# A change to a kernel

A Trainium2 kernel in raw Bass. Each change is traced through the code before it is run; then its result is given, and at the end why.

## The inputs

From the reference program:

~~~python
kernel_name = 'mk_adaln_ffn_d1_seqx_r4_ede8f9'
_drawn_inputs = setup_inputs
def setup_inputs(seed: int=0):
    np.random.seed(seed)
    _w = jnp.asarray
    def _rec_inputs():
        import jax
        import jax.numpy as jnp
        _rk = jax.random.key(seed)
        x = -0.000125 + 0.9999 * jax.random.normal(jax.random.fold_in(_rk, 1), (32, 256, 256), jnp.float32)
        _lenS = 256 - jax.random.randint(jax.random.fold_in(_rk, 7), (32,), 0, max(1, 256 // 4) + 1, jnp.int32)
        _lenS2 = 256 - jax.random.randint(jax.random.fold_in(_rk, 8), (32,), 0, max(1, 256 // 4) + 1, jnp.int32)
        cond_1024 = 0.00513981 + 1.0024 * jax.random.normal(jax.random.fold_in(_rk, 11), (32, 256), jnp.float32)
        return (x, cond_1024)
    x, cond_1024 = _rec_inputs()
    def _L0_cond_setup():
        import jax, jax.numpy as jnp
        import numpy as np
        IN_FEATURES = 256
        OUT_FEATURES = 256
        BATCH = 32
        SEQ = 256
        EPS = 1e-08
        key = jax.random.key(seed)
        k1, k2, k3 = jax.random.split(key, 3)
        Efou = jax.random.normal(k1, (BATCH, SEQ, IN_FEATURES), dtype=jnp.float32)
        y = jax.random.normal(k2, (BATCH, IN_FEATURES), dtype=jnp.float32)
        weight = jax.random.normal(k3, (IN_FEATURES, OUT_FEATURES), dtype=jnp.float32)
        return {'Efou': Efou, 'y': y, 'weight': weight}
    _L0_cond_all = _L0_cond_setup()
    _L0_cond_in = {k: v for k, v in _L0_cond_all.items() if k in ('weight',)}
    del _L0_cond_all
    def _L0_ffn_setup():
        import jax, jax.numpy as jnp
        import numpy as np
        B, S, D = (4, 512, 256)
        EXP = 4
        H = EXP * D
        E = 8
        TOP_K = 2
        key = jax.random.key(seed)
        ks = jax.random.split(key, 8)
        scale1 = 1.0 / np.sqrt(D)
        scale2 = 1.0 / np.sqrt(H)
        x = jax.random.normal(ks[0], (B, S, D), dtype=jnp.float32)
        W1 = jax.random.uniform(ks[1], (E, D, H), jnp.float32, -scale1, scale1)
        b1 = jax.random.uniform(ks[2], (E, H), jnp.float32, -scale1, scale1)
        W2 = jax.random.uniform(ks[3], (E, H, D), jnp.float32, -scale2, scale2)
        b2 = jax.random.uniform(ks[4], (E, D), jnp.float32, -scale2, scale2)
        Wr = jax.random.uniform(ks[5], (D, E), jnp.float32, -scale1, scale1)
        br = jax.random.uniform(ks[6], (E,), jnp.float32, -scale1, scale1)
        return {'input_emb': x, 'W1': W1, 'b1': b1, 'W2': W2, 'b2': b2, 'Wr': Wr, 'br': br}
    _L0_ffn_all = _L0_ffn_setup()
    _L0_ffn_in = {k: v for k, v in _L0_ffn_all.items() if k in ('W1', 'b1', 'W2', 'b2', 'Wr', 'br')}
    del _L0_ffn_all
    return {'x': x, 'cond_1024': cond_1024, 'L0_cond_weight': _L0_cond_in['weight'], 'L0_ffn_W1': _L0_ffn_in['W1'], 'L0_ffn_b1': _L0_ffn_in['b1'], 'L0_ffn_W2': _L0_ffn_in['W2'], 'L0_ffn_b2': _L0_ffn_in['b2'], 'L0_ffn_Wr': _L0_ffn_in['Wr'], 'L0_ffn_br': _L0_ffn_in['br']}
def setup_inputs(seed=0):
    import zlib
    import numpy as np
    out = dict(_drawn_inputs(seed))
    spreads = {}
    factors = {'L0_ffn_b1': 5.447, 'L0_ffn_b2': 4.419}
    for name, (base, spread) in spreads.items():
        noise = np.random.default_rng([zlib.crc32(name.encode()), seed]).standard_normal(out[name].shape)
        drawn = base * np.exp(spread * noise) if base else spread * noise
        out[name] = jnp.asarray(drawn.astype(out[name].dtype))
    for name, factor in factors.items():
        out[name] = (out[name] * factor).astype(out[name].dtype)
    return out
~~~

## The kernel

This version passes the check below. Parts that the changes do not touch are left out, as marked.

~~~python
import concourse.bass as bass
from concourse import mybir
from contextlib import ExitStack
def bass_adaln_moe_ffn(
    nc: bass.Bass,
    x: bass.AP,
    xT: bass.AP,
    condT: bass.AP,
    w: bass.AP,
    wT: bass.AP,
    wr: bass.AP,
    br: bass.AP,
    experts: bass.AP,
    b1: bass.AP,
    b2: bass.AP,
    slot_weight: bass.AP,
    out: bass.AP,
):
    f32 = mybir.dt.float32
    f32r = mybir.dt.float32r
    bf16 = mybir.dt.bfloat16
    i32 = mybir.dt.int32
    ALU = mybir.AluOpType
    ACT = mybir.ActivationFunctionType
    AX = mybir.AxisListType
    ds = bass.ds
    P = 128
    T, D = x.shape
    DC = D // P
    B = condT.shape[2]
    S = T // B
    ST = S // P
    NT = T // P
    E = br.shape[0]
    HC = b1.shape[2]
    NQ = experts.shape[1]
    CQ = HC // NQ
    QW = experts.shape[3]
    W1Q = DC * CQ * P
    TOPK = 2
    Q = (out.shape[0] - T) // P
    TB = Q * P
    MAXB = (TOPK * T + E * (TB - 1)) // TB
    NSC = MAXB * Q
    NJ = -(-T // TB)
    ZW = D + E
    EPS = 1e-8
    LAG = 2
    NHP = 2
    NHX = 4
    U = 8
    XG = 2
    NX = 4
    GT = U * ST
    NG = NT // GT
    NR = 21
    JW = 2 * E * 2
    TG = P // JW
    NTG = NT // TG
    HOT = 4
    INIT = 8
    z_rows = nc.dram_tensor("z_rows", (T + TB, ZW), f32, kind="Internal").ap()
    d_rows = nc.dram_tensor("d_rows", (B, ZW), f32, kind="Internal").ap()
    ctx = ExitStack()
    with ctx:
        def sb(name, shape, dt, stack=ctx):
            return stack.enter_context(nc.sbuf_tensor(name, shape, dt))
        def sem(name):
            return ctx.enter_context(nc.semaphore(name))
# ... lines 70 to 76 left out
        b2_all = sb("b2_all", [P, E, D], f32)
        ident = sb("ident", [P, P], f32)
        zero = sb("zero", [P, ZW], f32)
        raw = [sb(f"raw{k}", [P, QW], f32) for k in range(NQ)]
        cond_sb = sb("cond_sb", [P, DC, B], f32)
        ys = sb("ys", [P, DC, B], f32)
        ys2 = sb("ys2", [P, DC, B], f32)
        w_sb = sb("w_sb", [P, DC, D], f32)
        wT_sb = sb("wT_sb", [P, DC, D], f32)
        w2_sb = sb("w2_sb", [P, DC, D], f32)
        wr_sb = sb("wr_sb", [P, DC, E], f32)
        v = sb("v", [P, DC, B], f32)
        root = sb("root", [P, DC, B], f32)
        exp_tables = sb("exp_tables", [P, 1], f32)
        rough = sb("rough", [P, DC, B], f32)
        fix = sb("fix", [P, DC, B], f32)
        dT = sb("dT", [P, DC, B], f32)
        dwr = sb("dwr", [P, DC, B, E], f32)
        m_all = sb("m_all", [P, 2, DC, B * E], f32r)
        d_sb = sb("d_sb", [B, ZW], f32)
        br_rep = sb("br_rep", [P, E], f32)
        logit = sb("logit", [P, GT, E], f32)
        tie = sb("tie", [P, GT, E], f32)
        top = sb("top", [P, GT], f32)
        inv = sb("inv", [P, GT], f32)
        prob = sb("prob", [P, NT, E], f32)
        first = sb("first", [P, NT, E], f32)
        second = sb("second", [P, NT, E], f32)
        kept = sb("kept", [P, GT, E], f32)
        prefer = sb("prefer", [P, E], f32)
        chosen = sb("chosen", [P, E, NT], bf16)
        before = sb("before", [P, P], bf16)
# ... lines 109 to 131 left out
        z_all = sb("z_all", [P, NT, ZW], f32)
        stage_a = ExitStack()
        d_rep = sb("d_rep", [P, B, ZW], f32, stage_a)
        x_buf = sb("x_buf", [P, U // XG, DC, XG * S], f32, stage_a)
        x_s = [sb(f"x_s{u}", [P, DC, S], f32, stage_a) for u in range(2)]
        x_hi = [sb(f"x_hi{u}", [P, DC, S], f32r, stage_a) for u in range(NX)]
        x_lo = [sb(f"x_lo{u}", [P, DC, S], f32r, stage_a) for u in range(NX)]
        w_m = [sb(f"w_m{u}", [P, 2, DC, ZW], f32r, stage_a) for u in range(2)]
# ... lines 140 to 149 left out
        rank = sb("rank", [P, NT, E], f32, stage_r)
        mine = [sb(f"mine{k}", [P, NT, E], f32, stage_r) for k in range(TOPK)]
        hot = sb("hot", [P, TOPK, NT, 2, E, 2], bf16, stage_r)
# ... lines 153 to 168 left out
        psum = ctx.enter_context(nc.psum_tensor("psum", [P, 8, 512], f32))
        bank = [psum[:, i, :] for i in range(8)]
        d_ps, dr_ps = bank[0], bank[1]
        m_ps = [bank[2 + c] for c in range(DC)]
        z_ps = [psum[:, 4 + ST * u:4 + ST * (u + 1), 0:ZW] for u in range(2)]
        rank_ps, total_ps, table_ps, col_ps = bank[0], bank[1], bank[2], bank[3]
        BG = 512 // P
        part_ps = [bank[4 + i] for i in range(NTG // BG)]
# ... lines 177 to 190 left out
        s_drow = sem("s_drow")
        s_dst = sem("s_dst")
        s_drep = [sem(f"s_drep{g}") for g in range(NG)]
# ... lines 194 to 196 left out
        s_xhi = sem("s_xhi")
        s_xlo = sem("s_xlo")
        s_wm = sem("s_wm")
        s_zps = sem("s_zps")
        s_z = sem("s_z")
        s_route = sem("s_route")
        s_exp = sem("s_exp")
        s_chosen = sem("s_chosen")
        s_routed = sem("s_routed")
        s_zst = sem("s_zst")
        s_init = sem("s_init")
        s_rank = sem("s_rank")
        s_place = sem("s_place")
# ... lines 210 to 226 left out
        s_idxg = sem("s_idxg")
# ... lines 228 to 242 left out
        N_CONST = 17
        N_INPUTS = 4
        N_BIAS = 4
        N_BLOCKS = 4
        def blocks_of(eng):
            eng.wait_ge(s_blocks, N_BLOCKS)
            return eng.value_load(n_blocks[0:1, 0:1], min_val=2, max_val=MAXB)
        def last_of(eng):
            return eng.value_load(n_blocks[0:1, 1:2], min_val=1, max_val=MAXB - 1)
        def expert_of(eng, b):
            return eng.value_load(block_expert[0:1, ds(b, 1)], min_val=0, max_val=E - 1)
        block = ctx.enter_context(nc.Block())
        @block.sync
        def _(sp):
            sp.dma_start(cond_sb[:], condT).then_inc(s_in, 16)
            sp.dma_start(w_sb[:], w.rearrange("(c p) o -> p c o", p=P)).then_inc(s_in, 16)
            sp.dma_start(wT_sb[:], wT.rearrange("(c p) i -> p c i", p=P)).then_inc(s_in, 16)
            sp.dma_start(wr_sb[:], wr.rearrange("(c p) e -> p c e", p=P)).then_inc(s_in, 16)
            for g in range(U // XG):
                sp.dma_start(x_buf[:, g], xT[:, :, g * XG * S:(g + 1) * XG * S]).then_inc(s_x[g], 16)
            def copy_x(i):
                rows = T // INIT
                sp.dma_start(out[ds(i * rows, rows), :], x[ds(i * rows, rows), :]).then_inc(s_init, 16)
            def store_z(g):
                sp.wait_ge(s_routed, g + 1)
                sp.dma_start(z_rows[ds(g * GT * P, GT * P), :].rearrange("(n p) z -> p n z", p=P),
                             z_all[:, ds(g * GT, GT), :]).then_inc(s_zst, 16)
            def load_weights(e, k):
                sp.dma_start(raw[k][:], experts[e, k]).then_inc(s_raw[k], 16)
            def load_x(i):
                for g in range(U // XG):
                    sp.wait_ge(s_xs, ((i - 1) * U + (g + 1) * XG) * DC)
                    sp.dma_start(x_buf[:, g], xT[:, :, ds((i * U + g * XG) * S, XG * S)]).then_inc(s_x[g], 16)
            copy_x(0)
            sp.dma_start(br_rep[:], br.rearrange("(a e) -> a e", a=1).to_broadcast([P, E])).then_inc(s_bias, 16)
            sp.dma_start(weight_j[:], slot_weight).then_inc(s_bias, 16)
            sp.wait_ge(s_drow, 2)
            sp.dma_start(d_rows, d_sb[:]).then_inc(s_dst, 16)
            sp.wait_ge(s_dst, 16)
            def load_d(g):
                sp.dma_start(d_rep[:, g * U:(g + 1) * U, :].rearrange("p b z -> p (b z)"),
                             d_rows[g * U:(g + 1) * U, :].rearrange("(a b) z -> a (b z)", a=1)
                             .to_broadcast([P, U * ZW])).then_inc(s_drep[g], 16)
            for g in range(2):
                load_d(g)
# ... lines 288 to 318 left out
        def _(pool):
# ... lines 320 to 332 left out
            pool.affine_select(out=before[:], in_=before[:], compare_op=ALU.is_ge, fill=1.0, base=0,
                               pattern=[[-1, P]], channel_multiplier=1).then_inc(s_const, 1)
            pool.iota(prefer[:], pattern=[[-1, E]], base=E, channel_multiplier=0, **exact).then_inc(s_const, 1)
            pool.iota(steps[:], pattern=[[TB, NJ]], base=0, channel_multiplier=0, **exact).then_inc(s_const, 1)
            pool.iota(blocks[:], pattern=[[1, MAXB + 1]], base=0, channel_multiplier=0, **exact).then_inc(s_const, 1)
# ... lines 338 to 344 left out
                pool.dma_start(out[T + q * P:T + (q + 1) * P, :], zero[:, 0:D]).then_inc(s_put, 16)
            def x_lo_of(u, b):
                pool.wait_ge(s_xhi, b + 1)
                pool.tensor_tensor(out=x_lo[u % NX][:], in0=x_s[u % 2][:], in1=x_hi[u % NX][:].bitcast(f32),
                                   op=ALU.subtract).then_inc(s_xlo, 1)
            def router_columns(u, b, fresh):
                if not fresh:
                    pool.wait_ge(s_zps, b - 1)
                pool.tensor_copy(w_m[u % 2][:, :, :, D:ZW], m_all[:, :, :, ds(b * E, E)]).then_inc(s_wm, 1)
            pool.wait_ge(s_w, 6 * DC)
            for u in range(U):
# ... lines 356 to 362 left out
            for g in range(NTG):
                pool.tensor_scalar(col_hot[:, g, :], iota_col[:], col_j[:, g:g + 1], weight_j[:, g:g + 1],
                                   ALU.is_equal, ALU.mult).then_inc(s_colhot, 1)
            n = blocks_of(pool)
            pool.wait_ge(s_idx, 2)
            def gather(b, copied, count, constant):
                pool.tensor_copy(idx_get[:], idx_all[:, ds(b * Q, Q)]).then_inc(copied, 1)
                pool.wait_ge(*constant)
                pool.wait_ge(copied, count)
                for q in range(Q):
                    pool.indirect_dma_start(
                        out=z_row[:, q, :], out_offset=None, in_=z_rows,
                        in_offset=bass.IndirectOffsetOnAxis(ap=idx_get[:, q:q + 1], axis=0)).then_inc(s_get, 16)
            def row_free(b):
                pool.wait_ge(s_zt, b + 1)
                pool.wait_ge(s_rnext, b + 1)
            def scatter_add(b):
                pool.tensor_copy(idx_put[:], idx_all[:, ds(b * Q, Q)]).then_inc(s_idxp, 1)
                pool.wait_ge(s_init, INIT * 16)
                pool.wait_ge(s_idxp, b + 1)
                for q in range(Q):
                    pool.indirect_dma_start(
                        out=out, out_offset=bass.IndirectOffsetOnAxis(ap=idx_put[:, q:q + 1], axis=0),
                        in_=y[:, q, :], in_offset=None, compute_op=ALU.add).then_inc(s_put, 16)
            rows_stored = (s_zst, (NG + Q) * 16)
            gather(0, s_idxg0, 1, rows_stored)
            row_free(0)
            gather(1, s_idxg0, 2, rows_stored)
            with pool.Fori(1, n) as b:
                row_free(b)
                gather(b + 1, s_idxg, b, (s_routed, NG))
                pool.wait_ge(s_y, b * Q)
                pool.wait_ge(s_put, b * (16 * Q))
                scatter_add(b - 1)
# ... lines 397 to 404 left out
        def _(act):
            act.wait_ge(s_v, 1)
            act.activation(root[:], v[:], ACT.Sqrt).then_inc(s_root, 1)
            act.activation(exp_tables[:], v[:, 0, 0:1], ACT.Exp).then_inc(s_tables, 1)
            def x_hi_of(u, i, b):
                if u % XG == 0:
                    act.wait_ge(s_x[u // XG], (i + 1) * 16)
                for c in range(DC):
                    act.activation(x_s[u % 2][:, c, :], x_buf[:, u // XG, c, (u % XG) * S:(u % XG + 1) * S],
                                   ACT.Copy, scale=ys[:, c, ds(b, 1)]).then_inc(s_xs, 1)
                act.wait_ge(s_xs, (b + 1) * DC)
                act.activation(x_hi[u % NX][:], x_s[u % 2][:], ACT.Copy).then_inc(s_xhi, 1)
            def softmax_exp(g):
                act.wait_ge(s_route, g * NR + 3)
                act.activation(prob[:, ds(g * GT, GT), :], logit[:], ACT.Exp).then_inc(s_exp, 1)
            act.wait_ge(s_ys, 1)
            for u in range(U):
                if u >= NX:
                    act.wait_ge(s_zps, u - NX + 1)
                if u >= 2:
                    act.wait_ge(s_xlo, u - 1)
                x_hi_of(u, 0, u)
            with act.Fori(1, NG) as i:
                for u in range(U):
                    act.wait_ge(s_zps, i * U + u - NX + 1)
                    act.wait_ge(s_xlo, i * U + u - 1)
                    x_hi_of(u, i, i * U + u)
                    if u == 5:
                        softmax_exp(i - 1)
            softmax_exp(NG - 1)
            for k in range(TOPK):
                act.wait_ge(s_hot, 2 * (k + 1))
                act.activation(hot[:, k, :, 1], hot[:, k, :, 0], ACT.Copy, scale=row_no[:, 0:1]).then_inc(s_hot2, 1)
            act.wait_ge(s_colps, 1)
            act.activation(col_j[:], col_ps[:, 0:NTG], ACT.Copy).then_inc(s_colj, 1)
            for i in range(NTG // BG):
                act.wait_ge(s_part, (i + 1) * BG)
                act.activation(partial[:, i * 512:(i + 1) * 512], part_ps[i], ACT.Copy).then_inc(s_psb, 1)
            n = blocks_of(act)
            act.wait_ge(s_bias, N_BIAS * 16)
            def weights_hi(b, k, e, fresh):
                act.wait_ge(s_raw[k], e * 16 + 16)
                if not fresh:
                    act.wait_ge(s_h2, (b - 1) * HC + (k + 1) * CQ)
                act.activation(w_hi[k][:], raw[k][:], ACT.Copy).then_inc(s_whi, 1)
            def z_hi_of(b, fresh):
                act.wait_ge(s_zt, b + 1)
                if not fresh:
                    act.wait_ge(s_h1, b * HC)
                for c in range(DC):
                    act.activation(z_hi[:, c, :], zt_ps[c][:, 0:TB], ACT.Copy).then_inc(s_zhi, 1)
# ... lines 456 to 486 left out
        def _(dve):
            done = {}
            def step(ins, s):
                done[s.name] = done.get(s.name, 0) + 1
                ins.then_inc(s, 1)
                dve.wait_ge(s, done[s.name])
# ... lines 493 to 512 left out
            dve.tensor_tensor(out=dwr[:], in0=dT[:].unsqueeze(3).to_broadcast([P, DC, B, E]),
                              in1=wr_sb[:].unsqueeze(2).to_broadcast([P, DC, B, E]), op=ALU.mult).then_inc(s_d, 1)
            dve.wait_ge(s_dr, 1)
            dve.wait_ge(s_const, N_CONST)
            for c in range(DC):
                dve.tensor_copy(d_sb[:, c * P:(c + 1) * P], dr_ps[0:B, c * P:(c + 1) * P]).then_inc(s_drow, 1)
            dve.wait_ge(s_m, 1)
            for c in range(DC):
                dve.tensor_copy(m_all[:, 0, c, :], m_ps[c][:, 0:B * E]).then_inc(s_w, 1)
            dve.wait_ge(s_w, 5 * DC)
            for c in range(DC):
                dve.tensor_tensor(out=m_all[:, 1, c, :], in0=m_ps[c][:, 0:B * E],
                                  in1=m_all[:, 0, c, :].bitcast(f32), op=ALU.subtract).then_inc(s_w, 1)
            dve.wait_ge(s_w, 6 * DC)
            def z_of(u, b):
                dve.wait_ge(s_zps, b + 1)
                dve.tensor_tensor(out=z_all[:, ds(b * ST, ST), :], in0=z_ps[u % 2],
                                  in1=d_rep[:, ds(b, 1), :].to_broadcast([P, ST, ZW]), op=ALU.mult).then_inc(s_z, 1)
            def over_e(a):
                return a[:].unsqueeze(2).to_broadcast([P, GT, E])
            def route(u, g):
                tiles = ds(g * GT, GT)
                p_g, first_g, second_g = prob[:, tiles, :], first[:, tiles, :], second[:, tiles, :]
                prefer_g = prefer[:].unsqueeze(1).to_broadcast([P, GT, E])
                def step(n, ins):
                    ins.then_inc(s_route, 1)
                    dve.wait_ge(s_route, g * NR + n)
                if u == 0:
                    dve.wait_ge(s_z, (g + 1) * U)
                    step(1, dve.tensor_tensor(out=logit[:], in0=z_all[:, tiles, D:ZW],
                                              in1=br_rep[:].unsqueeze(1).to_broadcast([P, GT, E]), op=ALU.add))
                    step(2, dve.tensor_reduce(top[:], logit[:], AX.X, ALU.max))
                    step(3, dve.tensor_tensor(out=logit[:], in0=logit[:], in1=over_e(top), op=ALU.subtract))
                if u == 3:
                    dve.wait_ge(s_exp, g + 1)
                    step(4, dve.tensor_reduce(top[:], p_g, AX.X, ALU.add))
                    step(5, dve.reciprocal(inv[:], top[:]))
                    step(6, dve.tensor_tensor(out=p_g, in0=p_g, in1=over_e(inv), op=ALU.mult))
                if u == 4:
                    step(7, dve.tensor_reduce(top[:], p_g, AX.X, ALU.max))
                    step(8, dve.tensor_tensor(out=tie[:], in0=p_g, in1=over_e(top), op=ALU.is_equal))
                    step(9, dve.tensor_tensor(out=tie[:], in0=tie[:], in1=prefer_g, op=ALU.mult))
                    step(10, dve.tensor_reduce(top[:], tie[:], AX.X, ALU.max))
                if u == 5:
                    step(11, dve.tensor_tensor(out=first_g, in0=tie[:], in1=over_e(top), op=ALU.is_equal))
                    step(12, dve.scalar_tensor_tensor(out=logit[:], in0=first_g, scalar=-4.0, in1=p_g,
                                                      op0=ALU.mult, op1=ALU.add))
                    step(13, dve.tensor_reduce(top[:], logit[:], AX.X, ALU.max))
                    step(14, dve.tensor_tensor(out=tie[:], in0=logit[:], in1=over_e(top), op=ALU.is_equal))
                if u == 6:
                    step(15, dve.tensor_tensor(out=tie[:], in0=tie[:], in1=prefer_g, op=ALU.mult))
                    step(16, dve.tensor_reduce(top[:], tie[:], AX.X, ALU.max))
                    step(17, dve.tensor_tensor(out=second_g, in0=tie[:], in1=over_e(top), op=ALU.is_equal))
                    step(18, dve.tensor_tensor(out=tie[:], in0=first_g, in1=second_g, op=ALU.add))
                    dve.tensor_copy(chosen[:, :, tiles].rearrange("p e n -> p n e"), tie[:]).then_inc(s_chosen, 1)
                if u == 7:
                    step(19, dve.tensor_tensor(out=kept[:], in0=p_g, in1=tie[:], op=ALU.mult))
                    step(20, dve.tensor_reduce(top[:], kept[:], AX.X, ALU.add))
                    step(21, dve.reciprocal(inv[:], top[:]))
                    dve.tensor_tensor(out=z_all[:, tiles, D:ZW], in0=kept[:], in1=over_e(inv),
                                      op=ALU.mult).then_inc(s_routed, 1)
            dve.wait_ge(s_drep[0], 16)
            for u in range(U):
                z_of(u, u)
            dve.wait_ge(s_bias, 2 * 16)
            dve.wait_ge(s_drep[1], 16)
            for u in range(U):
                z_of(u, U + u)
                route(u, 0)
            for g in range(2, NG):
                dve.wait_ge(s_drep[g], 16)
            with dve.Fori(2, NG) as i:
                for u in range(U):
                    z_of(u, i * U + u)
                    route(u, i - 1)
            for u in range(U):
                route(u, NG - 1)
            def e_major(a):
                return a[:, 0:E * NT].rearrange("p (e n) -> p e n", e=E)
            def by_tile(a):
                return a[:, 0:E * NT].rearrange("p (e n) -> p n e", e=E)
            dve.wait_ge(s_zps, NT // ST)
            step(dve.memset(seen[:, 0:1], 0.0), s_place)
            dve.wait_ge(s_rank, 2)
# ... lines 597 to 602 left out
            dve.tensor_single_scalar(col_i[:], seen_i[:], P.bit_length() - 1,
                                     op=ALU.logical_shift_right).then_inc(s_place, 1)
            done[s_place.name] += 1
            step(dve.tensor_tensor(out=rank[:], in0=by_tile(rank_ps),
                                   in1=by_tile(rest_i), op=ALU.add), s_place)
            for k, best in enumerate((first, second)):
                step(dve.tensor_tensor(out=mine[k][:], in0=best[:], in1=rank[:], op=ALU.mult), s_place)
                step(dve.tensor_reduce(place[:, k, :], mine[k][:], AX.X, ALU.add), s_place)
            step(dve.tensor_scalar(over[:], place[:], float(P), None, ALU.is_ge), s_place)
            step(dve.scalar_tensor_tensor(out=row[:], in0=over[:], scalar=-float(P), in1=place[:],
                                          op0=ALU.mult, op1=ALU.add), s_place)
            for k, best in enumerate((first, second)):
                dve.tensor_tensor(out=hot[:, k, :, 0, :, 1], in0=best[:],
                                  in1=over[:, k, :].unsqueeze(2).to_broadcast([P, NT, E]), op=ALU.mult).then_inc(s_hot, 1)
                dve.wait_ge(s_hot, 2 * k + 1)
                dve.tensor_tensor(out=hot[:, k, :, 0, :, 0], in0=best[:], in1=hot[:, k, :, 0, :, 1],
                                  op=ALU.subtract).then_inc(s_hot, 1)
            step(dve.tensor_tensor(out=count_e[:], in0=seen[:, 1:E * NT + 1].rearrange("p (e n) -> p e n", e=E)[:, :, NT - 1],
                                   in1=start_e, op=ALU.subtract), s_place)
# ... lines 622 to 626 left out
            dve.tensor_copy(n_blocks[:, 0:1], nb_end[:, E - 1:E]).then_inc(s_blocks, 1)
            dve.tensor_scalar(n_blocks[:, 1:2], nb_end[:, E - 1:E], -1.0, None, ALU.add).then_inc(s_blocks, 1)
            step(dve.tensor_tensor(out=past[:], in0=blocks[:].unsqueeze(2).to_broadcast([P, MAXB + 1, E]),
                                   in1=nb_end[:].unsqueeze(1).to_broadcast([P, MAXB + 1, E]), op=ALU.is_ge), s_place)
            step(dve.tensor_reduce(ended[:], past[:], AX.X, ALU.add), s_place)
            dve.tensor_scalar(block_expert[:], ended[:], float(E - 1), None, ALU.min).then_inc(s_blocks, 1)
            for k in range(NQ):
                dve.memset(began[:, k:k + 1], 0.0).then_inc(s_wlo, 1)
# ... lines 635 to 655 left out
            def weights_lo(b, k):
                dve.wait_ge(s_whi, b * NQ + k + 1)
                dve.tensor_tensor(out=w_lo[k][:], in0=raw[k][:], in1=w_hi[k][:].bitcast(f32),
                                  op=ALU.subtract).then_inc(s_wlo, 1)
            def z_lo_of(b):
                for c in range(DC):
                    dve.wait_ge(s_zhi, b * DC + c + 1)
                    dve.tensor_tensor(out=z_lo[:, c, :], in0=zt_ps[c][:, 0:TB], in1=z_hi[:, c, :].bitcast(f32),
                                      op=ALU.subtract).then_inc(s_zlo, 1)
            def take_weights(b, fresh):
                e = expert_of(dve, b)
                dve.wait_ge(s_get, (b + 1) * (16 * Q))
                if not fresh:
                    dve.wait_ge(s_rcur, b)
                dve.tensor_copy(r_next[:], z_row[:, :, ds(e + D, 1)].rearrange("p q a -> p (q a)")).then_inc(s_rnext, 1)
            def y_of(b):
                dve.wait_ge(s_h2, (b + 1) * HC)
                dve.wait_ge(s_b2r, (b + 1) * Q)
                dve.wait_ge(s_put, (b + 1) * (16 * Q))
                for q in range(Q):
                    dve.scalar_tensor_tensor(out=y[:, q, :], in0=y_ps[q][:, 0:D], scalar=r_cur[:, q:q + 1],
                                             in1=b2_r[:, q, :], op0=ALU.mult, op1=ALU.add).then_inc(s_y, 1)
            def weights_of_block(b, fresh):
                dve.wait_ge(s_rnext, b + 1)
                if not fresh:
                    dve.wait_ge(s_y, b * Q)
                dve.tensor_copy(r_cur[:], r_next[:]).then_inc(s_rcur, 1)
# ... lines 683 to 714 left out
        def _(pe):
            pe.wait_ge(s_ys, 3)
            for oc in range(DC):
                for c in range(DC):
                    ins = pe.matmul(d_ps[:, oc * B:(oc + 1) * B], w2_sb[:, c, oc * P:(oc + 1) * P], ys2[:, c, :],
                                    start=(c == 0), stop=(c == DC - 1))
            ins.then_inc(s_sum, 1)
            pe.wait_ge(s_d, 5)
            pe.wait_ge(s_const, N_CONST)
            for c in range(DC):
                ins = pe.transpose(dr_ps[0:B, c * P:(c + 1) * P], dT[:, c, :], ident[:])
            ins.then_inc(s_dr, 1)
            pe.wait_ge(s_d, 6)
            for ic in range(DC):
                for c in range(DC):
                    ins = pe.matmul(m_ps[ic][:, 0:B * E], wT_sb[:, c, ic * P:(ic + 1) * P],
                                    dwr[:, c, :, :].rearrange("p b e -> p (b e)"), start=(c == 0), stop=(c == DC - 1))
            ins.then_inc(s_m, 1)
            def project(u, b):
                pe.wait_ge(s_xlo, b + 1)
                pe.wait_ge(s_wm, b + 1)
                for j in range(ST):
                    t = slice(j * P, (j + 1) * P)
                    for c in range(DC):
                        zp = z_ps[u % 2][:, j, :]
                        pe.matmul(zp, x_hi[u % NX][:, c, t], w_m[u % 2][:, 0, c, :], start=(c == 0), stop=False)
                        pe.matmul(zp, x_hi[u % NX][:, c, t], w_m[u % 2][:, 1, c, :], start=False, stop=False)
                        ins = pe.matmul(zp, x_lo[u % NX][:, c, t], w_m[u % 2][:, 0, c, :], start=False,
                                        stop=(c == DC - 1))
                ins.then_inc(s_zps, 1)
            pe.wait_ge(s_w, 6 * DC)
            for u in range(U):
                if u >= 2:
                    pe.wait_ge(s_z, u - 1)
                project(u, u)
            with pe.Fori(1, NG) as i:
                for u in range(U):
                    pe.wait_ge(s_z, i * U + u - 1)
                    project(u, i * U + u)
            pe.wait_ge(s_chosen, NG)
            chosen_all = chosen[:].rearrange("p e n -> p (e n)")
            pe.matmul(rank_ps[:, 0:NT * E], before[:], chosen_all, start=True, stop=True).then_inc(s_rank, 1)
            pe.matmul(total_ps[:, 0:NT * E], ones_bf[:], chosen_all, start=True, stop=True).then_inc(s_rank, 1)
            pe.wait_ge(s_colof, 4)
            for g in range(NTG):
                ins = pe.matmul(col_ps[:, g:g + 1],
                                col_of[:, g * TG:(g + 1) * TG].rearrange("p t s e o -> p (t s e o)"),
                                ident_bf[:, 0:1], start=True, stop=True)
            ins.then_inc(s_colps, 1)
            pe.wait_ge(s_hot2, TOPK)
            for g in range(NTG):
# ... lines 766 to 780 left out
            def transpose_z(b):
                pe.wait_ge(s_get, (b + 1) * (16 * Q))
                for c in range(DC):
                    for q in range(Q):
                        ins = pe.transpose(zt_ps[c][:, q * P:(q + 1) * P], z_row[:, q, c * P:(c + 1) * P], ident[:])
                ins.then_inc(s_zt, 1)
            def w1(part, c, dc):
                o = dc * CQ * P + (c % CQ) * P
                return part[c // CQ][:, o:o + P]
            def w2(part, c):
                o = W1Q + (c % CQ) * D
                return part[c // CQ][:, o:o + D]
# ... lines 793 to 805 left out
            def second_product(b, c, fresh):
                pe.wait_ge(s_hlo, b * HC + c + 1)
                if c == 0 and not fresh:
                    pe.wait_ge(s_y, b * Q)
                for q in range(Q):
                    hi = h_hi[c % NHX][:, q * P:(q + 1) * P]
                    lo = h_lo[c % NHX][:, q * P:(q + 1) * P]
                    yp = y_ps[q][:, 0:D]
                    pe.matmul(yp, hi, w2(w_hi, c), start=(c == 0), stop=False)
                    pe.matmul(yp, hi, w2(w_lo, c), start=False, stop=False)
                    ins = pe.matmul(yp, lo, w2(w_hi, c), start=False, stop=(c == HC - 1))
                ins.then_inc(s_h2, 1)
            def block_of_pe(b, fresh):
                for c in range(HC):
                    if c == HC - 1:
                        transpose_z(b + 1)
                    first_product(b, c, fresh)
                    if c >= LAG:
                        second_product(b, c - LAG, fresh)
                for c in range(HC - LAG, HC):
                    second_product(b, c, fresh)
# ... lines 827 to 830 left out
def kernel(**inputs):
# ... lines 832 to 835 left out
    P = 128
    Q = 3
    a = {k: _np.asarray(v) for k, v in inputs.items()}
    x = a["x"]
    B, S, D = x.shape
    w = a["L0_cond_weight"]
    W1, W2 = a["L0_ffn_W1"], a["L0_ffn_W2"]
    E, _, H = W1.shape
    HC, DC, NQ = H // P, D // P, 4
# ... lines 845 to 858 left out
    NT = B * S // P
    JW = 4 * E
# ... lines 861 to 865 left out
    args = [nc.dram_tensor(k, v.shape, _mybir.dt.from_np(v.dtype), kind="ExternalInput").ap()
            for k, v in arrays.items()]
    out = nc.dram_tensor("out", (B * S + Q * P, D), _mybir.dt.from_np(x.dtype), kind="ExternalOutput").ap()
# ... lines 869 to 872 left out
~~~

## The check

Each version is built for the chip and then run in the instruction-level simulator with its race detector on. The run must end, and the outputs must be finite and agree with the reference within bounds. A version can fail by a data race, a semaphore race, a deadlock, NaN or inf, wrong values, a read of memory that it has not written, or a refusal by the build. The simulator fills memory that was never written with NaN and refuses most reads of bytes that still belong to an earlier tile.

## Change 1, to the kernel above

~~~diff
--- before.py
+++ after.py
@@ -50,10 +50,12 @@
     NHX = 4
     U = 8
     XG = 2
+    NS = 4
     NX = 4
     GT = U * ST
     NG = NT // GT
-    NR = 21
+    N_BEST = 10
+    N_NEXT = 12
     JW = 2 * E * 2
     TG = P // JW
     NTG = NT // TG
@@ -77,13 +79,16 @@
         b2_all = sb("b2_all", [P, E, D], f32)
         ident = sb("ident", [P, P], f32)
         zero = sb("zero", [P, ZW], f32)
+        start = ExitStack()
+        w_sb = sb("w_sb", [P, DC, D], f32, start)
+        wT_sb = sb("wT_sb", [P, DC, D], f32, start)
+        w2_sb = sb("w2_sb", [P, DC, D], f32, start)
+        dwr = sb("dwr", [P, DC, B, E], f32, start)
+        start.close()
         raw = [sb(f"raw{k}", [P, QW], f32) for k in range(NQ)]
         cond_sb = sb("cond_sb", [P, DC, B], f32)
         ys = sb("ys", [P, DC, B], f32)
         ys2 = sb("ys2", [P, DC, B], f32)
-        w_sb = sb("w_sb", [P, DC, D], f32)
-        wT_sb = sb("wT_sb", [P, DC, D], f32)
-        w2_sb = sb("w2_sb", [P, DC, D], f32)
         wr_sb = sb("wr_sb", [P, DC, E], f32)
         v = sb("v", [P, DC, B], f32)
         root = sb("root", [P, DC, B], f32)
@@ -91,7 +96,6 @@
         rough = sb("rough", [P, DC, B], f32)
         fix = sb("fix", [P, DC, B], f32)
         dT = sb("dT", [P, DC, B], f32)
-        dwr = sb("dwr", [P, DC, B, E], f32)
         m_all = sb("m_all", [P, 2, DC, B * E], f32r)
         d_sb = sb("d_sb", [B, ZW], f32)
         br_rep = sb("br_rep", [P, E], f32)
@@ -99,7 +103,14 @@
         tie = sb("tie", [P, GT, E], f32)
         top = sb("top", [P, GT], f32)
         inv = sb("inv", [P, GT], f32)
-        prob = sb("prob", [P, NT, E], f32)
+        best = sb("best", [P, GT], f32)
+        rest = sb("rest", [P, GT, E], f32)
+        tie2 = sb("tie2", [P, GT, E], f32)
+        top2 = sb("top2", [P, GT], f32)
+        inv2 = sb("inv2", [P, GT], f32)
+        both = sb("both", [P, GT, E], f32)
+        expo = sb("expo", [P, GT, E], f32)
+        prob = sb("prob", [P, GT, E], f32)
         first = sb("first", [P, NT, E], f32)
         second = sb("second", [P, NT, E], f32)
         kept = sb("kept", [P, GT, E], f32)
@@ -133,7 +144,7 @@
         stage_a = ExitStack()
         d_rep = sb("d_rep", [P, B, ZW], f32, stage_a)
         x_buf = sb("x_buf", [P, U // XG, DC, XG * S], f32, stage_a)
-        x_s = [sb(f"x_s{u}", [P, DC, S], f32, stage_a) for u in range(2)]
+        x_s = [sb(f"x_s{u}", [P, DC, S], f32, stage_a) for u in range(NS)]
         x_hi = [sb(f"x_hi{u}", [P, DC, S], f32r, stage_a) for u in range(NX)]
         x_lo = [sb(f"x_lo{u}", [P, DC, S], f32r, stage_a) for u in range(NX)]
         w_m = [sb(f"w_m{u}", [P, 2, DC, ZW], f32r, stage_a) for u in range(2)]
@@ -170,7 +181,8 @@
         bank = [psum[:, i, :] for i in range(8)]
         d_ps, dr_ps = bank[0], bank[1]
         m_ps = [bank[2 + c] for c in range(DC)]
-        z_ps = [psum[:, 4 + ST * u:4 + ST * (u + 1), 0:ZW] for u in range(2)]
+        NZ = 8 // ST
+        z_ps = [psum[:, (4 + ST * u) % 8:(4 + ST * u) % 8 + ST, 0:ZW] for u in range(NZ)]
         rank_ps, total_ps, table_ps, col_ps = bank[0], bank[1], bank[2], bank[3]
         BG = 512 // P
         part_ps = [bank[4 + i] for i in range(NTG // BG)]
@@ -199,10 +211,10 @@
         s_wm = sem("s_wm")
         s_zps = sem("s_zps")
         s_z = sem("s_z")
-        s_route = sem("s_route")
+        s_best = sem("s_best")
+        s_next = sem("s_next")
         s_exp = sem("s_exp")
         s_chosen = sem("s_chosen")
-        s_routed = sem("s_routed")
         s_zst = sem("s_zst")
         s_init = sem("s_init")
         s_rank = sem("s_rank")
@@ -264,7 +276,7 @@
                 rows = T // INIT
                 sp.dma_start(out[ds(i * rows, rows), :], x[ds(i * rows, rows), :]).then_inc(s_init, 16)
             def store_z(g):
-                sp.wait_ge(s_routed, g + 1)
+                sp.wait_ge(s_next, (g + 1) * N_NEXT)
                 sp.dma_start(z_rows[ds(g * GT * P, GT * P), :].rearrange("(n p) z -> p n z", p=P),
                              z_all[:, ds(g * GT, GT), :]).then_inc(s_zst, 16)
             def load_weights(e, k):
@@ -345,7 +357,7 @@
                 pool.dma_start(out[T + q * P:T + (q + 1) * P, :], zero[:, 0:D]).then_inc(s_put, 16)
             def x_lo_of(u, b):
                 pool.wait_ge(s_xhi, b + 1)
-                pool.tensor_tensor(out=x_lo[u % NX][:], in0=x_s[u % 2][:], in1=x_hi[u % NX][:].bitcast(f32),
+                pool.tensor_tensor(out=x_lo[u % NX][:], in0=x_s[u % NS][:], in1=x_hi[u % NX][:].bitcast(f32),
                                    op=ALU.subtract).then_inc(s_xlo, 1)
             def router_columns(u, b, fresh):
                 if not fresh:
@@ -390,7 +402,7 @@
             gather(1, s_idxg0, 2, rows_stored)
             with pool.Fori(1, n) as b:
                 row_free(b)
-                gather(b + 1, s_idxg, b, (s_routed, NG))
+                gather(b + 1, s_idxg, b, (s_next, NG * N_NEXT))
                 pool.wait_ge(s_y, b * Q)
                 pool.wait_ge(s_put, b * (16 * Q))
                 scatter_add(b - 1)
@@ -406,31 +418,37 @@
             act.wait_ge(s_v, 1)
             act.activation(root[:], v[:], ACT.Sqrt).then_inc(s_root, 1)
             act.activation(exp_tables[:], v[:, 0, 0:1], ACT.Exp).then_inc(s_tables, 1)
-            def x_hi_of(u, i, b):
+            def x_s_of(u, i, b):
                 if u % XG == 0:
                     act.wait_ge(s_x[u // XG], (i + 1) * 16)
                 for c in range(DC):
-                    act.activation(x_s[u % 2][:, c, :], x_buf[:, u // XG, c, (u % XG) * S:(u % XG + 1) * S],
+                    act.activation(x_s[u % NS][:, c, :], x_buf[:, u // XG, c, (u % XG) * S:(u % XG + 1) * S],
                                    ACT.Copy, scale=ys[:, c, ds(b, 1)]).then_inc(s_xs, 1)
+            def x_hi_of(u, b):
                 act.wait_ge(s_xs, (b + 1) * DC)
-                act.activation(x_hi[u % NX][:], x_s[u % 2][:], ACT.Copy).then_inc(s_xhi, 1)
+                act.activation(x_hi[u % NX][:], x_s[u % NS][:], ACT.Copy).then_inc(s_xhi, 1)
             def softmax_exp(g):
-                act.wait_ge(s_route, g * NR + 3)
-                act.activation(prob[:, ds(g * GT, GT), :], logit[:], ACT.Exp).then_inc(s_exp, 1)
+                act.wait_ge(s_best, g * N_BEST + 3)
+                act.activation(expo[:], logit[:], ACT.Exp).then_inc(s_exp, 1)
             act.wait_ge(s_ys, 1)
             for u in range(U):
-                if u >= NX:
-                    act.wait_ge(s_zps, u - NX + 1)
-                if u >= 2:
-                    act.wait_ge(s_xlo, u - 1)
-                x_hi_of(u, 0, u)
+                if u >= NS:
+                    act.wait_ge(s_xlo, u - NS + 1)
+                x_s_of(u, 0, u)
+                if u > NX:
+                    act.wait_ge(s_zps, u - NX)
+                if u >= 1:
+                    x_hi_of(u - 1, u - 1)
             with act.Fori(1, NG) as i:
                 for u in range(U):
-                    act.wait_ge(s_zps, i * U + u - NX + 1)
-                    act.wait_ge(s_xlo, i * U + u - 1)
-                    x_hi_of(u, i, i * U + u)
-                    if u == 5:
+                    act.wait_ge(s_xlo, i * U + u - NS + 1)
+                    x_s_of(u, i, i * U + u)
+                    act.wait_ge(s_zps, i * U + u - NX)
+                    x_hi_of((u - 1) % U, i * U + u - 1)
+                    if u == 6:
                         softmax_exp(i - 1)
+            act.wait_ge(s_zps, NG * U - NX)
+            x_hi_of(U - 1, NG * U - 1)
             softmax_exp(NG - 1)
             for k in range(TOPK):
                 act.wait_ge(s_hot, 2 * (k + 1))
@@ -526,67 +544,100 @@
             dve.wait_ge(s_w, 6 * DC)
             def z_of(u, b):
                 dve.wait_ge(s_zps, b + 1)
-                dve.tensor_tensor(out=z_all[:, ds(b * ST, ST), :], in0=z_ps[u % 2],
+                dve.tensor_tensor(out=z_all[:, ds(b * ST, ST), :], in0=z_ps[u % NZ],
                                   in1=d_rep[:, ds(b, 1), :].to_broadcast([P, ST, ZW]), op=ALU.mult).then_inc(s_z, 1)
             def over_e(a):
                 return a[:].unsqueeze(2).to_broadcast([P, GT, E])
-            def route(u, g):
+            prefer_g = prefer[:].unsqueeze(1).to_broadcast([P, GT, E])
+            def best_step(n, g, has_next):
+                if n == 1:
+                    dve.wait_ge(s_z, (g + 1) * U)
+                else:
+                    dve.wait_ge(s_best, g * N_BEST + n - 1)
+                if n == 1:
+                    ins = dve.tensor_tensor(out=logit[:], in0=z_all[:, ds(g * GT, GT), D:ZW],
+                                            in1=br_rep[:].unsqueeze(1).to_broadcast([P, GT, E]), op=ALU.add)
+                if n == 2:
+                    ins = dve.tensor_reduce(top[:], logit[:], AX.X, ALU.max)
+                if n == 3:
+                    ins = dve.tensor_tensor(out=logit[:], in0=logit[:], in1=over_e(top), op=ALU.subtract)
+                if n == 4:
+                    dve.wait_ge(s_exp, g + 1)
+                    ins = dve.tensor_reduce(top[:], expo[:], AX.X, ALU.add)
+                if n == 5:
+                    ins = dve.reciprocal(inv[:], top[:])
+                if n == 6:
+                    if has_next:
+                        dve.wait_ge(s_next, (g - 1) * N_NEXT + 9)
+                    ins = dve.tensor_tensor(out=prob[:], in0=expo[:], in1=over_e(inv), op=ALU.mult)
+                if n == 7:
+                    ins = dve.tensor_reduce(top[:], prob[:], AX.X, ALU.max)
+                if n == 8:
+                    ins = dve.tensor_tensor(out=tie[:], in0=prob[:], in1=over_e(top), op=ALU.is_equal)
+                if n == 9:
+                    ins = dve.tensor_tensor(out=tie[:], in0=tie[:], in1=prefer_g, op=ALU.mult)
+                if n == 10:
+                    ins = dve.tensor_reduce(best[:], tie[:], AX.X, ALU.max)
+                ins.then_inc(s_best, 1)
+            def next_step(n, g):
                 tiles = ds(g * GT, GT)
-                p_g, first_g, second_g = prob[:, tiles, :], first[:, tiles, :], second[:, tiles, :]
-                prefer_g = prefer[:].unsqueeze(1).to_broadcast([P, GT, E])
-                def step(n, ins):
-                    ins.then_inc(s_route, 1)
-                    dve.wait_ge(s_route, g * NR + n)
-                if u == 0:
-                    dve.wait_ge(s_z, (g + 1) * U)
-                    step(1, dve.tensor_tensor(out=logit[:], in0=z_all[:, tiles, D:ZW],
-                                              in1=br_rep[:].unsqueeze(1).to_broadcast([P, GT, E]), op=ALU.add))
-                    step(2, dve.tensor_reduce(top[:], logit[:], AX.X, ALU.max))
-                    step(3, dve.tensor_tensor(out=logit[:], in0=logit[:], in1=over_e(top), op=ALU.subtract))
-                if u == 3:
-                    dve.wait_ge(s_exp, g + 1)
-                    step(4, dve.tensor_reduce(top[:], p_g, AX.X, ALU.add))
-                    step(5, dve.reciprocal(inv[:], top[:]))
-                    step(6, dve.tensor_tensor(out=p_g, in0=p_g, in1=over_e(inv), op=ALU.mult))
-                if u == 4:
-                    step(7, dve.tensor_reduce(top[:], p_g, AX.X, ALU.max))
-                    step(8, dve.tensor_tensor(out=tie[:], in0=p_g, in1=over_e(top), op=ALU.is_equal))
-                    step(9, dve.tensor_tensor(out=tie[:], in0=tie[:], in1=prefer_g, op=ALU.mult))
-                    step(10, dve.tensor_reduce(top[:], tie[:], AX.X, ALU.max))
-                if u == 5:
-                    step(11, dve.tensor_tensor(out=first_g, in0=tie[:], in1=over_e(top), op=ALU.is_equal))
-                    step(12, dve.scalar_tensor_tensor(out=logit[:], in0=first_g, scalar=-4.0, in1=p_g,
-                                                      op0=ALU.mult, op1=ALU.add))
-                    step(13, dve.tensor_reduce(top[:], logit[:], AX.X, ALU.max))
-                    step(14, dve.tensor_tensor(out=tie[:], in0=logit[:], in1=over_e(top), op=ALU.is_equal))
-                if u == 6:
-                    step(15, dve.tensor_tensor(out=tie[:], in0=tie[:], in1=prefer_g, op=ALU.mult))
-                    step(16, dve.tensor_reduce(top[:], tie[:], AX.X, ALU.max))
-                    step(17, dve.tensor_tensor(out=second_g, in0=tie[:], in1=over_e(top), op=ALU.is_equal))
-                    step(18, dve.tensor_tensor(out=tie[:], in0=first_g, in1=second_g, op=ALU.add))
-                    dve.tensor_copy(chosen[:, :, tiles].rearrange("p e n -> p n e"), tie[:]).then_inc(s_chosen, 1)
-                if u == 7:
-                    step(19, dve.tensor_tensor(out=kept[:], in0=p_g, in1=tie[:], op=ALU.mult))
-                    step(20, dve.tensor_reduce(top[:], kept[:], AX.X, ALU.add))
-                    step(21, dve.reciprocal(inv[:], top[:]))
-                    dve.tensor_tensor(out=z_all[:, tiles, D:ZW], in0=kept[:], in1=over_e(inv),
-                                      op=ALU.mult).then_inc(s_routed, 1)
-            dve.wait_ge(s_drep[0], 16)
+                first_g, second_g = first[:, tiles, :], second[:, tiles, :]
+                if n == 1:
+                    dve.wait_ge(s_best, (g + 1) * N_BEST)
+                else:
+                    dve.wait_ge(s_next, g * N_NEXT + n - 1)
+                if n == 1:
+                    ins = dve.tensor_tensor(out=first_g, in0=tie[:], in1=over_e(best), op=ALU.is_equal)
+                if n == 2:
+                    ins = dve.scalar_tensor_tensor(out=rest[:], in0=first_g, scalar=-4.0, in1=prob[:],
+                                                   op0=ALU.mult, op1=ALU.add)
+                if n == 3:
+                    ins = dve.tensor_reduce(top2[:], rest[:], AX.X, ALU.max)
+                if n == 4:
+                    ins = dve.tensor_tensor(out=tie2[:], in0=rest[:], in1=over_e(top2), op=ALU.is_equal)
+                if n == 5:
+                    ins = dve.tensor_tensor(out=tie2[:], in0=tie2[:], in1=prefer_g, op=ALU.mult)
+                if n == 6:
+                    ins = dve.tensor_reduce(top2[:], tie2[:], AX.X, ALU.max)
+                if n == 7:
+                    ins = dve.tensor_tensor(out=second_g, in0=tie2[:], in1=over_e(top2), op=ALU.is_equal)
+                if n == 8:
+                    ins = dve.tensor_tensor(out=both[:], in0=first_g, in1=second_g, op=ALU.add)
+                if n == 9:
+                    dve.tensor_copy(chosen[:, :, tiles].rearrange("p e n -> p n e"), both[:]).then_inc(s_chosen, 1)
+                    ins = dve.tensor_tensor(out=kept[:], in0=prob[:], in1=both[:], op=ALU.mult)
+                if n == 10:
+                    ins = dve.tensor_reduce(top2[:], kept[:], AX.X, ALU.add)
+                if n == 11:
+                    ins = dve.reciprocal(inv2[:], top2[:])
+                if n == 12:
+                    ins = dve.tensor_tensor(out=z_all[:, tiles, D:ZW], in0=kept[:], in1=over_e(inv2), op=ALU.mult)
+                ins.then_inc(s_next, 1)
+            BEST = ((1, 2), (3,), (), (), (4, 5), (6, 7), (8, 9), (10,))
+            NEXT = ((1, 2), (3, 4), (5, 6), (7, 8), (9,), (10,), (11,), (12,))
+            def route(u, g_best, g_next):
+                for k in range(2):
+                    if g_next is not None and k < len(NEXT[u]):
+                        next_step(NEXT[u][k], g_next)
+                    if k < len(BEST[u]):
+                        best_step(BEST[u][k], g_best, g_next is not None)
             for u in range(U):
                 z_of(u, u)
             dve.wait_ge(s_bias, 2 * 16)
             dve.wait_ge(s_drep[1], 16)
             for u in range(U):
                 z_of(u, U + u)
-                route(u, 0)
+                route(u, 0, None)
             for g in range(2, NG):
                 dve.wait_ge(s_drep[g], 16)
             with dve.Fori(2, NG) as i:
                 for u in range(U):
                     z_of(u, i * U + u)
-                    route(u, i - 1)
+                    route(u, i - 1, i - 2)
             for u in range(U):
-                route(u, NG - 1)
+                route(u, NG - 1, NG - 2)
+            for n in range(1, N_NEXT + 1):
+                next_step(n, NG - 1)
             def e_major(a):
                 return a[:, 0:E * NT].rearrange("p (e n) -> p e n", e=E)
             def by_tile(a):
@@ -605,17 +656,17 @@
             done[s_place.name] += 1
             step(dve.tensor_tensor(out=rank[:], in0=by_tile(rank_ps),
                                    in1=by_tile(rest_i), op=ALU.add), s_place)
-            for k, best in enumerate((first, second)):
-                step(dve.tensor_tensor(out=mine[k][:], in0=best[:], in1=rank[:], op=ALU.mult), s_place)
+            for k, is_mine in enumerate((first, second)):
+                step(dve.tensor_tensor(out=mine[k][:], in0=is_mine[:], in1=rank[:], op=ALU.mult), s_place)
                 step(dve.tensor_reduce(place[:, k, :], mine[k][:], AX.X, ALU.add), s_place)
             step(dve.tensor_scalar(over[:], place[:], float(P), None, ALU.is_ge), s_place)
             step(dve.scalar_tensor_tensor(out=row[:], in0=over[:], scalar=-float(P), in1=place[:],
                                           op0=ALU.mult, op1=ALU.add), s_place)
-            for k, best in enumerate((first, second)):
-                dve.tensor_tensor(out=hot[:, k, :, 0, :, 1], in0=best[:],
+            for k, is_mine in enumerate((first, second)):
+                dve.tensor_tensor(out=hot[:, k, :, 0, :, 1], in0=is_mine[:],
                                   in1=over[:, k, :].unsqueeze(2).to_broadcast([P, NT, E]), op=ALU.mult).then_inc(s_hot, 1)
                 dve.wait_ge(s_hot, 2 * k + 1)
-                dve.tensor_tensor(out=hot[:, k, :, 0, :, 0], in0=best[:], in1=hot[:, k, :, 0, :, 1],
+                dve.tensor_tensor(out=hot[:, k, :, 0, :, 0], in0=is_mine[:], in1=hot[:, k, :, 0, :, 1],
                                   op=ALU.subtract).then_inc(s_hot, 1)
             step(dve.tensor_tensor(out=count_e[:], in0=seen[:, 1:E * NT + 1].rearrange("p (e n) -> p e n", e=E)[:, :, NT - 1],
                                    in1=start_e, op=ALU.subtract), s_place)
@@ -736,7 +787,7 @@
                 for j in range(ST):
                     t = slice(j * P, (j + 1) * P)
                     for c in range(DC):
-                        zp = z_ps[u % 2][:, j, :]
+                        zp = z_ps[u % NZ][:, j, :]
                         pe.matmul(zp, x_hi[u % NX][:, c, t], w_m[u % 2][:, 0, c, :], start=(c == 0), stop=False)
                         pe.matmul(zp, x_hi[u % NX][:, c, t], w_m[u % 2][:, 1, c, :], start=False, stop=False)
                         ins = pe.matmul(zp, x_lo[u % NX][:, c, t], w_m[u % 2][:, 0, c, :], start=False,
@@ -744,12 +795,14 @@
                 ins.then_inc(s_zps, 1)
             pe.wait_ge(s_w, 6 * DC)
             for u in range(U):
-                if u >= 2:
-                    pe.wait_ge(s_z, u - 1)
+                if u == 1:
+                    pe.wait_ge(s_drow, 2)
+                if u >= NZ:
+                    pe.wait_ge(s_z, u - NZ + 1)
                 project(u, u)
             with pe.Fori(1, NG) as i:
                 for u in range(U):
-                    pe.wait_ge(s_z, i * U + u - 1)
+                    pe.wait_ge(s_z, i * U + u - NZ + 1)
                     project(u, i * U + u)
             pe.wait_ge(s_chosen, NG)
             chosen_all = chosen[:].rearrange("p e n -> p (e n)")
~~~

### Trace

1. Hunks in order.
- Constants: `NS = 4`, `N_BEST = 10`, `N_NEXT = 12`; `NR` goes.
- SBUF: `w_sb`, `wT_sb`, `w2_sb`, `dwr` move into a stack `start` that closes before `raw` is placed. New: `best`, `rest`, `tie2`, `top2`, `inv2`, `both`, `expo`. `prob` shrinks to one group. `x_s` gets 4 slots.
- PSUM: `z_ps` gets `NZ = 4` slots.
- Semaphores: `s_best` and `s_next` replace `s_route` and `s_routed`; `store_z` and `gather` wait on `s_next`.
- Pool: `x_s[u % NS]`. ACT: `x_s_of` runs one unit ahead of `x_hi_of`; exp moves to u == 6 and writes `expo`.
- DVE: routing becomes `best_step` and `next_step`, interleaved over two groups; loop name `is_mine`.
- PE: a wait on `s_drow`, and waits for four `z_ps` slots.

2. Numbers: T=8192, S=256, DC=2, ST=2, NT=64, B=32, E=8, U=8, GT=16, NG=4. There are 32 units, 8 per group.

3. PSUM slots: `(4 + ST*u) % 8` gives banks 4-5, 6-7, 0-1, 2-3. Does project(2) hit banks 0-1 while `d_ps` or `dr_ps` is live? `dr_ps` is last read by the two `d_sb` copies, which increment `s_drow`. PE waits `s_drow >= 2` at u == 1, before unit 2. `d_ps` feeds `dT`, and PE has waited `s_d >= 5` before transposing `dT`. Unit 3 uses banks 2-3; the `m_ps` reads end at `s_w` 12, which PE waits for before unit 0. The old tenants are all gone.

4. Reuse of `z_ps`: project(b) overwrites unit b-4 and needs `s_z >= b-3`. The prologue at u=4 waits 1; i=1, u=0 waits 8-4+1=5, so z_of(4) is done; the last, b=31, waits 28. Exact. Afterwards `rank_ps` and `total_ps` take banks 0-1 behind `s_chosen >= 4`. The last chosen copy comes after best step 1 of group 3, which waits `s_z >= 32`, so no z read is left.

5. `x_s` slots: x_s_of(b) overwrites b-4 and waits `s_xlo >= b-3`. At u=4 that is 1; at b=8 it is 5, meaning x_lo(4) finished. Pool's x_lo waits `s_xhi`, so ACT's own read in x_hi(b-4) is finished too. Closed.

6. `x_hi` slots: x_hi(b) overwrites b-4 and needs project(b-4), `s_zps >= b-3`. Prologue u=5 writes b=4 with `s_zps >= 1`. Loop i=1, u=0 writes b=7, slot 7%4=3, waiting 4, so project(3) is done. The middle trip i=2, u=3 writes b=18 waiting 15. The tail waits 28 for b=31. Each of units 0 to 31 gets x_hi once: 0-6 in the prologue, 7-30 in the loop, 31 after. x_hi(b) waits `s_xs >= (b+1)*DC`; only ACT increments that, in strict FIFO by the Trainium skill's page on PSUM. `x_lo` slot reuse follows from x_hi, since Pool waits `s_xhi`.

7. Deadlock between ACT's exp and DVE? At i=1, u=6, ACT waits `s_best >= 3`. DVE issues best 3 in its u=1, after z_of(9), needing project(9) and x_hi(9), which ACT issues at u=2. That is earlier. DVE's best 4 at u=4 follows z_of(12), whose x_hi(12) is issued at ACT u=5. Reaching u=6 needs x_lo(10) and `s_zps >= 10`, neither needing z_of beyond unit 12. The x data for u=6 wait only on x_s of the earlier group. No cycle there. The tail exp(3) waits 33, and DVE gives it in the final route.

8. Routing order. Steps per group: BEST lists 1-10 once, NEXT 1-12 once. `route(u, 0, None)`, then i=2 with (1, 0), i=3 with (2, 1), then (3, 2), then next(3). All four groups pass both halves.

9. `expo`: exp(g) writes after `s_best >= 10g+3`, hence after best 6 of g-1. `logit` of g+1 is written after best 4 of g waited for `s_exp`, so ACT's read is over.

10. `tie`, `best`, `prob` shared across groups: could best of group g overwrite what next of g-1 still reads? Best 6 waits `s_next >= (g-1)*12+9`. Next 9 is the last reader of `prob` and is issued at u=4; best 6 is at u=5. For g=1 the value is 9. Next 1, the reader of `tie` and `best`, is included, and best 8 and 10 come later. For g=0 there is no next, and `has_next` is false. The wait can always be met by an instruction already issued.

11. Same-engine chains: each step waits for its predecessor's count, as the VectorE page requires for read-after-write. Best 1 does not wait for best 10, but writes only `logit`; best 2 waits `10g+1`, which needs all earlier increments. Next 1 waits `(g+1)*10` and writes a fresh tile range of `first`; next 2 waits `12g+1`, covering `rest` and `top2`. The chosen copy reads `both`; it precedes next 9 in the DVE FIFO, and the following group's next 8 waits past that count.

12. z weights: next 12 writes `z_all[..., D:ZW]`; its last reader, best 1, is long done. `store_z(g)` waits `(g+1)*12`, exactly next 12 of g. Pool's constant is 48, the full total.

13. Does the later completion of group g hang the sync queue? Group 0 now finishes in DVE's i=2, needing units 16-23. A `store_z(0)` issued ahead of `load_x(2)` would block; the order of those calls is in lines left out, so nothing is decided.

14. `start` overlay: 2+2+2+2 KiB lies under `raw0` and `raw1` (QW=1024 floats, 4 KiB each). Could a raw DMA land before PE reads `wT_sb` and `dwr`? The first `load_weights` call is left out. A load after `load_x(1)` is ordered: that needs `s_xs` 16, hence x_lo(3), which Pool starts only after `s_w` 12, hence after `s_m`. A call directly after `load_d` would not be ordered. Open, without evidence of a fault.

15. Space: 8 KiB leaves through the overlay, `x_s` adds 4 KiB, and the small tensors about offset the smaller `prob`; it shrinks. All new operands are f32 in SBUF on DVE or ACT, which is legal. Renaming the loop variable to `is_mine` keeps `best` bound to the tile inside `best_step`.

16. The stage_r tensors over stage_a: `s_zps >= 32` on DVE still implies that all x_s, x_lo and x_hi uses are over, and `s_z` 32 closes `d_rep`.

17. Weighing: every printed counter closes. The riskiest new access is best 6 overwriting the single-group `prob`, closed by `dve.wait_ge(s_next, (g - 1) * N_NEXT + 9)`. What remains is the unseen sync order, for the raw overlay and for `store_z`. The forecast is a pass, with a hang or a race as the leftover risk.

Verdict before the run: it passes the check (chance of passing: 74 in 100).

### Result

The version failed with a data race.

~~~text
RaceCondition: Single-core race (core 0)
READ(d_rep) without proper synchronization with prior op WRITE(d_rep) that updates s_drep0 to 16, but this READ only waited on s_drep0 >= 0. The prior op is SDMA packets on HWDGE queue of SP (qSPDynamicHW) engines 0,1,2,3,4,5,6,7,8,9,10,11,12,13,14,15 (#12 on engine 0).
Prior Instruction I-66 :  SP DMACopy wait:S[s_dst]>=16 out=[dt.float32@d_rep_set:[[8448, 128], [1, 2112]]] in=[dt.float32@d_rows_set:[[0, 128], [1, 2112]]] queue=qSPDynamicHW mode=Copy oob_is_err=True cce_op=AluOpType.bypass single_packet=False ant_dge_precooked=True  update:S[s_drep0]+=16
Current Instruction I-1327 : DVE TensorTensor wait:S[s_zps]>=1 out=[dt.float32@z_all_set:[[16896, 128], [1, 528]]] in=[dt.float32@psum_set+2048:[[4096, 128], [512, 2], [1, 264]], dt.float32@d_rep_set:[[8448, 128], [0, 2], [1, 264]]] op=AluOpType.mult  update:S[s_z]++1
~~~

## Trying a fix

The message pairs SP instruction I-66, the `d_rep` broadcast that raises `s_drep0` to 16 and itself waits `s_dst >= 16`, with DVE instruction I-1327, which waits only `s_zps >= 1`. The first DVE loop calls `z_of(u, u)`, which multiplies by `d_rep[:, ds(b, 1), :]` of the first group. The PE reaches `s_zps` 1 without any use of `d_rep`, so that count says nothing about the DMA. The change deleted `dve.wait_ge(s_drep[0], 16)` with the end of the old `route`. The waits for `s_drep[1]` and for `s_drep[g]` from 2 on remain in front of their groups. A repair must supply the full count of 16 before the first multiply. The DVE queue in front of that loop is the right place: no printed wait there covers group 0.

~~~diff
--- before.py
+++ after.py
@@ -622,4 +622,5 @@
                     if k < len(BEST[u]):
                         best_step(BEST[u][k], g_best, g_next is not None)
+            dve.wait_ge(s_drep[0], 16)
             for u in range(U):
                 z_of(u, u)
~~~

With the wait back, all group 0 multiplies follow the landed broadcast, and the other three groups keep theirs. No cycle appears: the load needs `s_drow` 2 and `s_dst` 16, both reached before DVE comes to this wait. No count or space changes. The remaining risk is what the early stop hid, chiefly the `raw` overlay on `wT_sb` and `dwr` and the position of `store_z`, which rest on left-out sync lines. A pass is more likely than not. Chance of passing: 80 in 100.

The patched version passed the check.

The run confirms the cure: the patched version passed, though it was not run on a chip. The one line restores the order that was lost and gives up no part of the change; the check asks for no other repair. The forecast's "both reached before DVE comes to this wait" is false of `s_dst`: a DMA raises it and DVE does not wait for it. It is safe because that DMA needs nothing that DVE issues later.

## Why change 1 failed

The rule is the Trainium skill's, on its DMA page: only the full increment of 16 means that the data has landed. SP's own `sp.wait_ge(s_dst, 16)` orders the load after `d_rows` and does not hold DVE. Before the change, the deleted wait alone protected units 0 to 7. A chip is exposed too: stale `d_rep` bytes could scale `z_all` (not run).

The trace in hindsight. No step mentions the removed line `-            dve.wait_ge(s_drep[0], 16)`, and none listed the waits that the DVE hunk took away; step 10 looked only at the new ones. Step 16 then says "`s_z` 32 closes `d_rep`", which concerns the end of its life and takes the first write for granted.

The printed code showed the gap: the new text waits for `s_drep[1]` and for `s_drep[g]` from 2 up, never for index 0.

Step 17's "every printed counter closes" was therefore false. The open questions of steps 13 and 14 turned out to hide no fault that the check finds: the patched version keeps the same overlay and the same sync order, and passed.

To carry over. When a diff replaces a large block, list each removed wait and find what now gives the order that it gave, or why that order is no longer needed; for semaphores kept in a list such as `s_drep[g]`, check for every index that the first read of the bytes its DMA writes is still ordered after the full count, by a wait on that index or by another wait that implies it.
